# A change to a kernel

A Trainium2 kernel in raw Bass. Each change is traced through the code before it is run; then its result is given, and at the end why.

## The inputs

The reference program's inputs, by name, type and shape:

~~~text
x: float32 [16, 128, 128]
ctx_1024: float32 [16, 128, 128]
mask_Bx1xSxS2_ff0: float32 [16, 1, 128, 128]
L0_attn_Wq: float32 [128, 128]
L0_attn_bq: float32 [128]
L0_attn_Wk: float32 [128, 128]
L0_attn_bk: float32 [128]
L0_attn_Wv: float32 [128, 128]
L0_attn_bv: float32 [128]
L0_attn_Wo: float32 [128, 128]
L0_attn_bo: float32 [128]
L0_attn_Wpk: float32 [128, 128]
L0_attn_bpk: float32 [128]
L0_attn_Wpq: float32 [128, 128]
L0_attn_bpq: float32 [128]
L0_attn_rel_emb: float32 [128, 128]
L0_ffn_w_gate: float32 [352, 128]
L0_ffn_w_up: float32 [352, 128]
L0_ffn_w_down: float32 [128, 352]
L1_attn_w_qkv: float32 [192, 128]
L1_attn_w_out: float32 [128, 64]
L1_xattn_Wq: float32 [8, 8]
L1_xattn_Wk: float32 [8, 8]
L1_xattn_Wv: float32 [8, 8]
L1_xattn_Wo: float32 [128, 128]
L1_xattn_bo: float32 [128]
L1_ffn_in_proj_w: float32 [384, 128]
L1_ffn_in_proj_b: float32 [384]
L1_ffn_out_proj_w: float32 [128, 128]
L1_ffn_out_proj_b: float32 [128]
L1_ffn_ln1_g: float32 [128]
L1_ffn_ln1_b: float32 [128]
L1_ffn_ln2_g: float32 [128]
L1_ffn_ln2_b: float32 [128]
L1_ffn_w_group: float32 [128, 4]
L1_ffn_b_group: float32 [4]
L1_ffn_w_expert: float32 [4, 128, 2]
L1_ffn_b_expert: float32 [4, 2]
L1_ffn_w1: float32 [8, 128, 256]
L1_ffn_b1: float32 [8, 256]
L1_ffn_w2: float32 [8, 256, 128]
L1_ffn_b2: float32 [8, 128]
~~~

## The kernel

This version passes the check below. Parts that the changes do not touch are left out, as marked.

~~~python
from contextlib import ExitStack
import numpy as np
import concourse.bass as bass
from concourse import mybir
ALU = mybir.AluOpType
ACT = mybir.ActivationFunctionType
F32 = mybir.dt.float32
BF16 = mybir.dt.bfloat16
I32 = mybir.dt.int32
AX = mybir.AxisListType
B, S, D = 16, 128, 128
GB = 4
NG = B // GB
NH = 2
JH = GB // NH
H, DH = 16, 8
C = 64
RG = 4
CR = C // RG
FF = 352
QB = 16
NE, EF = 8, 256
HU = H // 2
UH = 2 * JH
CU = 8
US = C // CU
QD = C // 4
PAIRS = [(0, 0), (1, 0), (2, 0), (0, 1), (1, 1), (0, 2)]
ROWS = len(PAIRS) + 3
CAUSAL = -1.0e30
MASKED = -1.0e20
EPS = 1e-5
FIRST = [("WqT", D), ("WkT", D), ("WvT", D), ("WpkT", D), ("WpqT", D), ("rel", D), ("WoT", D),
         ("bq", 1), ("bk", 1), ("bpk", 1), ("bpq", 1), ("bv", D), ("bo", D),
         ("ident", D), ("anti", D), ("hmask", H), ("ones", D), ("qmask", QD * QD), ("smask", 4)]
SECOND = [("decay", D), ("window", D),
          ("A_qkT", D), ("A_kqT", D), ("A_vT", C), ("A_oT", D),
          ("X_q", D), ("X_k", D), ("X_v", D), ("X_oT", D), ("X_bo", D),
# ... lines 39 to 42 left out
EXPERTS = [("E_w1", NE * EF), ("E_w2", 2 * NE * D)]
RAW = [("wgate", 3 * D), ("wup", 3 * D), ("wdown", FF)]
def columns(fields):
    at, out = 0, {}
    for name, n in fields:
        out[name] = (at, n)
        at += n
    return out, at
def group_work(stages):
    work = []
    def add(step, cost, *after):
        work.append((step, cost, after))
# ... lines 55 to 132 left out
BEHIND = (0.0, 6.0, 35.0, 43.0)
HASTE = {"L": -14.5, "R": 1.2, "F": -10.3, "A": 0.0, "X": 0.0, "M": -9.4, "E": 0.0}
LAST = {"L": ("oP",), "R": ("o",), "F": ("d",), "A": ("oP",), "X": ("oP",), "M": ("oP",), "E": ("end",)}
def vector_cost(step):
    s, k, i = step
    if k == "v" and s != "R":
        return 0.0
    if k == "k":
        return 5.0
    if k == "oP" or (s, k) in (("R", "o"), ("F", "d")):
        return 3.2 if s == "M" else 2.6
    return {"p2c": 1.3, "qk": 2.5, "qk0": 1.0, "qk1": 5.0, "nT": 0.4, "s": 0.3, "v": 0.7, "rt": 5.0, "y": 5.3,
            "gu": 2.0 + 12.0 * (i % JH == JH - 1),
            "end": 2.8, "pv": 0.7 * (i % 2), "apv": 1.0 * (i % US == US - 1)}.get(k, 0.0)
def sequence(step):
    s, k, i = step
    if k in ("c2p", "p2c"):
        return 0
    if k in ("qk", "tr", "pv"):
        return i // 2
    if k in ("dots", "apv"):
        return i // US
    if k == "h":
        return JH * (i // (2 * NE))
    halves = k in ("q", "k", "qk0", "qk1", "rt") or (k == "v" and s != "R") or (s, k) == ("E", "cT")
    return JH * i if halves else i
def buffered(steps):
    units = [(s, i) for s, k, i in steps if k in ("qk", "dots")]
    turns = [(s, i) for s, k, i in steps if k == "tr"]
    return {u: n % 2 for n, u in enumerate(units)}, {u: n % 2 for n, u in enumerate(turns)}
# ... lines 163 to 165 left out
    after = {step: a for step, c, a in work}
    follow = {step: [] for step in cost}
    for step, c, a in work:
# ... lines 169 to 171 left out
    def way_to_end(step):
        if step not in way:
            way[step] = cost[step] + vector_cost(step) + max([lag + way_to_end(x) for x, lag in follow[step]], default=0.0)
        return way[step]
# ... lines 176 to 178 left out
    def room(step):
        s, k, i = step
        if k in ("qk", "dots"):
            n = len(scores)
            return n < 2 or (scores[n - 2][0], "apv" if scores[n - 2][0] == "A" else "tr", scores[n - 2][1]) in ended
        n = len(weights)
        return k != "tr" or n < 2 or (weights[n - 2][0], "pv", weights[n - 2][1]) in ended
# ... lines 186 to 189 left out
        step = next(x for x in able if when[x] <= now)
# ... lines 191 to 196 left out
        if step[1] in ("qk", "dots"):
# ... lines 198 to 201 left out
SETUP = [("setup", "rel", 0), ("setup", "rel", 1), ("setup", "pos", 0), ("setup", "pos", 1)] + \
# ... lines 203 to 215 left out
    if k == "end":
        return []
    return [("T", step)]
def half_of(key):
    s, k, i = key
    return i // {"pv": UH, "apv": US * JH, "b2": JH}[k]
class Ring:
    def __init__(self, tiles, full, free, setup, group, choose=None):
        self.tiles, self.full, self.free = tiles, full, free
        self.waited = {}
        first, per, at = [0, 0], [0, 0], {}
        for n, key in enumerate(setup):
            at[key] = (n % 2, first[n % 2])
            first[n % 2] += 1
        self.at = {key: (p, n, 0) for key, (p, n) in at.items()}
        at = {}
        for n, key in enumerate(group):
# ... lines 233 to 236 left out
    def tile(self, key):
        return self.tiles[self.at[key][0]]
    def due(self, eng, sem, g, n, per):
        at = id(eng), id(sem), per
        if n > self.waited.get(at, 0):
            self.waited[at] = n
            yield sem, g * per + n if per else n
    def emptied(self, pe, g, key):
        p, n, per = self.at[key]
        return self.due(pe, self.free[p], g, n + 1, per)
    def filled(self, eng, g, key):
        p, n, per = self.at[key]
        return self.due(eng, self.full[p], g, n + 1, per)
    def taken(self, eng, g, *keys):
        for key in sorted(keys, key=lambda key: -self.at[key][1]):
            p, n, per = self.at[key]
            yield from self.due(eng, self.free[p], g, n + 2, per)
    def full_of(self, key):
        return self.full[self.at[key][0]]
    def free_of(self, key):
        return self.free[self.at[key][0]]
class Signal:
    def __init__(self, sem, keys):
        self.sem, self.keys, self.given = sem, list(keys), 0
        self.at = {key: n + 1 for n, key in enumerate(self.keys)}
    def next(self, key):
        assert self.keys[self.given] == key, (self.keys[self.given], key)
        self.given += 1
        return self.sem
    def count(self, g, *keys):
        return self.sem, g * len(self.keys) + max(self.at[key] for key in keys)
def build(nc, t, stages):
    steps = group_steps(stages)
    score_of, weight_of = buffered(steps)
    xin = {s: n for n, s in enumerate(stages)}
    NX = len(stages)
    with ExitStack() as ctx:
        def sb(name, shape, dt=F32):
            return ctx.enter_context(nc.sbuf_tensor(name, shape, dt))
        def sem(name):
            return ctx.enter_context(nc.semaphore(name))
        def ring(name, width):
            tiles = [ctx.enter_context(nc.psum_tensor(f"ps_{name}{i}", [128, width], F32)) for i in range(2)]
            use = [[key for step in ss for r, key in ring_uses(step) if r == name] for ss in (SETUP, steps)]
            return Ring(tiles, [sem(f"{name}{i}_full") for i in range(2)],
                        [sem(f"{name}{i}_free") for i in range(2)], *use, half_of if name == "P" else None)
        W, T, P = ring("W", 1024), ring("T", 512), ring("P", 512)
        c1, n1 = columns(FIRST)
        c2, n2 = columns(SECOND)
        c3, n3 = columns(RAW)
        wt1, wt2 = sb("weights1", [128, n1]), sb("weights2", [128, n2])
        cb = sb("consts_bf16", [128, 2 * D], BF16)
        identb, causal = cb[:, 0:D], cb[:, D:2 * D]
        def w(name, rows=128):
            if name in c1:
                return wt1[0:rows, c1[name][0]:sum(c1[name])]
            return wt2[0:rows, c2[name][0]:sum(c2[name])]
        ident, ones1 = w("ident"), w("ones", 1)
# ... lines 295 to 304 left out
        PK = sb("pos_key", [128, 2 * S])
        PQ = sb("pos_query", [128, 2 * S])
        V = sb("values", [128, GB, H, DH + 1])
        VA = sb("channel_values", [128, GB, C])
        Sb = [sb(f"scores{i}", [128, 1024]) for i in range(2)]
        ET = [sb(f"weightsT{i}", [128, 1024]) for i in range(2)]
        O = sb("heads_out", [128, GB, D])
        OT = sb("heads_outT", [128, GB, S])
        RES = sb("residual", [128, GB, D])
# ... lines 314 to 316 left out
        small = sb("small", [128, 16 + (H + C + 1) * GB])
# ... lines 318 to 326 left out
        Qexp, Kexp, C2P, P2C = (sb(n, [128, GB * H * S]) for n in ("q_by_head", "k_by_head", "c2p", "p2c"))
# ... lines 328 to 336 left out
        def part(n):
            f_at[0] += n
            return Qexp[:, f_at[0] - n:f_at[0]]
        RH = GB * H * S // NH
# ... lines 341 to 344 left out
        QR = [P2C[:, RH * h:RH * h + RH // 2].bitcast(BF16) for h in range(NH)]
        KR = [P2C[:, RH * h + RH // 2:RH * h + RH].bitcast(BF16) for h in range(NH)]
        n = JH * S
        asplit = [[C2P[:, RH * h + n * i:RH * h + n * i + n] for i in range(7)] for h in range(NH)]
        def parts(h, at):
            at += RH * h
            return C2P[:, at:at + 3 * n // 2].bitcast(BF16).rearrange("p (s f) -> p s f", s=3)
        qpart, kpart = [parts(h, 7 * n) for h in range(NH)], [parts(h, 9 * n) for h in range(NH)]
        VZ = Kexp[:].rearrange("p (j q c) -> p j q c", j=GB, q=QD)
        c4, n4 = columns(EXPERTS)
        experts = Qexp[:, 0:n4]
        ew1, ew2 = (experts[:, c4[n][0]:sum(c4[n])] for n in ("E_w1", "E_w2"))
        HID = [C2P[:, RH * h:RH * h + RH].rearrange("p (i t) -> p i t", i=2 * NE) for h in range(NH)]
# ... lines 358 to 363 left out
        sigs = {}
        def each(*kinds, of=stages):
            return [(s, i) for s, k, i in steps if k in kinds and s in of]
        def signal(name, keys):
            if keys:
                sigs[name] = Signal(sem(name), keys)
# ... lines 370 to 400 left out
        def turned(eng, g, s, h, k="xT"):
            for due in T.taken(eng, g, *[(s, k, j) for j in range(JH * h, JH * h + JH)]):
                eng.wait_ge(*due)
        def half(x, h):
            return x[:, JH * h:JH * h + JH, :]
# ... lines 406 to 410 left out
        def spread_queries(engine, j):
            return engine.tensor_tensor(qexp4[:, j], qT[:, j, :].unsqueeze(1).to_broadcast([128, H, S]),
                                        w("hmask").unsqueeze(2).to_broadcast([128, H, S]), ALU.mult)
        block = ctx.enter_context(nc.Block())
        @block.sync
        def _(sp):
            sp.dma_start(wt1[:], t["weights1"]).then_inc(loaded1, 16)
            sp.dma_start(raw, t["raw"]).then_inc(loaded3, 16)
            sp.dma_start(cb[:], t["consts_bf16"]).then_inc(loadedb, 16)
            def rows(name, g):
                return t[name].rearrange("b t d -> t b d")[:, bass.ds(g * GB, GB), :]
            def load(g):
                sp.dma_start(xs[0][:], rows("x", g)).then_inc(x_loaded, 16)
            def load_context(g):
                sp.dma_start(ctxt[:], rows("ctx", g)).then_inc(ctx_loaded, 16)
            def load_mask(g):
                sp.dma_start(maskt[:], rows("mask", g)).then_inc(mask_loaded, 16)
# ... lines 428 to 434 left out
                def put(dst, row, src):
                    sp.dma_start(dst[row:128:32], src).then_inc(qk_rows_loaded[h], 16)
# ... lines 437 to 444 left out
            def all_of(s):
                return [(s, j) for j in range(GB)]
# ... lines 447 to 473 left out
        def _(pe):
            mm = nc.tensor.matmul
            def fill(g, step):
# ... lines 477 to 483 left out
                if s == "setup":
                    for due in T.emptied(pe, 0, step):
                        pe.wait_ge(*due)
                    o = T.tile(step)
# ... lines 488 to 500 left out
                if k == "xT":
                    o = T.tile(step)
# ... lines 503 to 512 left out
                elif k in ("q", "k"):
                    o = T.tile(step)
# ... lines 515 to 519 left out
                elif k == "v" and s != "R":
                    o = T.tile(step)
# ... lines 522 to 530 left out
                elif k == "c2p":
# ... lines 532 to 535 left out
                    for n in range(16):
                        q = 16 * i + n
                        last = mm(W.tile(step)[:, 64 * n:64 * n + 64], lhsT=PK[:, S - 1 - q:2 * S - 1 - q],
                                  rhs=qexpb[:, :, q], start=True, stop=True)
                    last.then_inc(W.full_of(step), 1)
                elif k == "p2c":
                    if i == 0:
                        pe.wait_ge(*sigs["kexp_ready"].count(g, *[(s, j) for j in range(GB)]))
                    for n in range(16):
                        q = 16 * i + n
                        last = mm(W.tile(step)[:, 64 * n:64 * n + 64], lhsT=PQ[:, S - 1 - q:2 * S - 1 - q],
                                  rhs=kexpb[:, :, q], start=True, stop=True)
                    last.then_inc(W.full_of(step), 1)
                elif k == "qk":
                    o, j = W.tile(step), i // 2
# ... lines 551 to 566 left out
                elif k == "tr":
                    pe.wait_ge(*sigs["probs_ready"].count(g, (s, i)))
                    for b in range(2):
# ... lines 570 to 572 left out
                        for h in range(4):
                            c0 = 512 * b + 128 * h
                            last = pe.transpose(T.tile(key)[:, 128 * h:128 * h + 128], Sb[score_of[s, i]][:, c0:c0 + 128], ident)
                        last.then_inc(T.full_of(key), 1)
                elif k == "pv":
# ... lines 578 to 586 left out
                    for h in range(HU):
                        hh = HU * second + h
                        last = mm(P.tile(key)[:, 9 * hh:9 * hh + 9], lhsT=ET[weight_of[s, i]][:, 128 * h:128 * h + 128],
# ... lines 590 to 592 left out
                elif k == "oT":
# ... lines 594 to 599 left out
                    pe.transpose(T.tile(step)[:, 0:D], O[:, i, :], ident).then_inc(T.full_of(step), 1)
                elif k == "oP":
                    o = T.tile(step)
# ... lines 603 to 610 left out
                elif s == "R":
                    o = T.tile(step)
# ... lines 613 to 627 left out
                elif s == "F":
                    if k == "gu":
                        o = W.tile(step)
                        for due in T.taken(pe, g, (s, "xT", i)):
                            pe.wait_ge(*due)
                        mm(o[:, 0:FF], lhsT=xqT[i], rhs=wgT[:], start=True, stop=True)
                        mm(o[:, 512:512 + FF], lhsT=xqT[i], rhs=wuT[:], start=True, stop=True).then_inc(W.full_of(step), 1)
                    elif k == "hT":
                        o = T.tile(step)
# ... lines 637 to 641 left out
                    else:
                        o = T.tile(step)
# ... lines 644 to 650 left out
                elif s == "A":
                    if k in ("qk0", "qk1"):
                        turned(pe, g, s, i)
                        mm(T.tile(step)[:, 0:JH * S], lhsT=w("A_qkT" if k == "qk0" else "A_kqT"),
                                    rhs=half(xT, i).rearrange("p j t -> p (j t)"), start=True, stop=True) \
                        .then_inc(T.full_of(step), 1)
                    elif k == "dots":
                        j, c0 = i // US, CU * (i % US)
                        o, h = W.tile(step), i // (US * JH)
                        if i % (US * JH) == 0:
                            pe.wait_ge(qk_rows_loaded[h], 16 * 2 * ROWS * (g + 1))
                            pe.wait_ge(loadedb, 16)
                        for b in range(2):
                            mm(o[:, 512 * b:512 * b + 512], lhsT=causal, rhs=identb.unsqueeze(1).to_broadcast([128, 4, 128]),
                               start=True, stop=False, skip_group_check=True)
                            for n in range(4):
                                c = c0 + 4 * b + n
                                p, f = 32 * (c // CR), JH * S * (c % CR) + 128 * (j % JH)
                                last = mm(o[:, 512 * b + 128 * n:512 * b + 128 * n + 128], lhsT=KR[h][p:p + ROWS, f:f + 128],
                                          rhs=QR[h][p:p + ROWS, f:f + 128], start=False, stop=n == 3, skip_group_check=True)
                        last.then_inc(W.full_of(step), 1)
                    elif k == "apv":
                        j, q0 = i // US, CU // 4 * (i % US)
                        key = ("A", "apv", US * j)
                        if q0 == 0:
                            for due in P.emptied(pe, g, key):
                                pe.wait_ge(*due)
                            pe.wait_ge(*sigs["ones_spread"].count(g, (s, j)))
                            pe.wait_ge(*sigs["values_spread"].count(g, (s, j)))
                        for due in W.taken(pe, g, (s, "dots", i)):
                            pe.wait_ge(*due)
                        for b in range(2):
                            last = mm(P.tile(key)[:], lhsT=VZ[:, j, q0 + b, :], rhs=Sb[score_of[s, i]][:, 512 * b:512 * b + 512],
                                      start=q0 + b == 0, stop=q0 + b == QD - 1, skip_group_check=True)
                        if q0 + 2 == QD:
                            last.then_inc(P.full_of(key), 1)
                    else:
                        for due in P.taken(pe, g, (s, "apv", US * i)):
                            pe.wait_ge(*due)
                        pe.transpose(T.tile(step)[:, 0:D], RES[:, i, :], ident).then_inc(T.full_of(step), 1)
                elif s == "E":
                    if k == "rt":
                        o = T.tile(step)
# ... lines 694 to 698 left out
                    elif k == "cT":
                        o = T.tile(step)
# ... lines 701 to 704 left out
                    elif k == "h":
# ... lines 706 to 708 left out
                        mm(T.tile(step)[:, 0:JH * S], lhsT=ew1[:, 128 * f:128 * f + 128],
                                    rhs=half(xT, h).rearrange("p j t -> p (j t)"), start=True, stop=True) \
                        .then_inc(T.full_of(step), 1)
                    elif k == "y":
                        o, key, h, j = W.tile(step), ("E", "b2", i), i // JH, i % JH
                        for due in T.taken(pe, g, *[(s, "h", 2 * NE * (h + 1) - n) for n in (1, 2)], (s, "cT", h)):
                            pe.wait_ge(*due)
                        mm(P.tile(key)[:, 0:D], lhsT=combineT[0:NE, 128 * i:128 * i + 128], rhs=w("E_b2", NE),
                                    start=True, stop=True).then_inc(P.full_of(key), 1)
                        for e in range(NE):
                            for b in range(2):
# ... lines 720 to 736 left out
        def _(act):
            A = nc.scalar.activation
            act.dma_start(wt2[:], t["weights2"]).then_inc(loaded2, 16)
            def take(g, step):
                s, k, i = step
                if s == "setup":
                    if k == "rel":
                        for due in T.filled(act, 0, step):
                            act.wait_ge(*due)
                        ins = nc.scalar.copy(relT[:, i, :], T.tile(step)[:, 0:D])
                        ins.then_inc(T.free_of(step), 1)
                    if k in ("gate", "up", "down"):
                        for due in T.filled(act, 0, step):
                            act.wait_ge(*due)
                        o = T.tile(step)
# ... lines 752 to 758 left out
                if k == "xT":
                    for due in T.filled(act, g, step):
                        act.wait_ge(*due)
                    ins = nc.scalar.copy(xqT[i] if s == "F" else xT[:, i, :], T.tile(step)[:, 0:D])
                    ins.then_inc(T.free_of(step), 1)
                elif k in ("q", "k"):
                    for due in T.filled(act, g, step):
                        act.wait_ge(*due)
                    o = T.tile(step)[:, 0:JH * S]
# ... lines 768 to 776 left out
                elif k == "v" and s != "R":
                    for due in T.filled(act, g, step):
                        act.wait_ge(*due)
                    if s == "A":
                        ins = nc.scalar.copy(half(VA, i), T.tile(step)[:, 0:JH * C].rearrange("p (j c) -> p j c", j=JH))
                    else:
                        ins = nc.scalar.copy(V[:, JH * i:JH * i + JH, :, 0:DH],
                                             T.tile(step)[:, 0:JH * D].rearrange("p (j h d) -> p j h d", j=JH, h=H))
                    ins.then_inc(T.free_of(step), 1)
                elif k == "c2p":
                    for due in W.filled(act, g, step):
                        act.wait_ge(*due)
                    ins = nc.scalar.copy(c2pb[:, :, 16 * i:16 * i + 16], W.tile(step)[:].rearrange("p (q b) -> p b q", q=16))
# ... lines 790 to 798 left out
                elif k == "tr":
                    for b in range(2):
# ... lines 801 to 803 left out
                        ins = nc.scalar.copy(ET[weight_of[s, i]][:, 512 * b:512 * b + 512], T.tile(key)[:])
                        ins.then_inc(T.free_of(key), 1)
                elif k == "oT":
# ... lines 807 to 809 left out
                    ins = nc.scalar.copy(OT[0:n, i, :], T.tile(step)[0:n, 0:D])
                    ins.then_inc(T.free_of(step), 1)
                elif s == "R" and k == "cT":
                    for due in T.filled(act, g, step):
                        act.wait_ge(*due)
                    ins = nc.scalar.copy(ctxT[:, i, :], T.tile(step)[:, 0:D])
                    ins.then_inc(T.free_of(step), 1)
                elif s == "F" and k == "gu":
                    for due in W.filled(act, g, step):
                        act.wait_ge(*due)
                    A(eg[i // JH][:, FF * (i % JH):FF * (i % JH) + FF], W.tile(step)[:, 0:FF], ACT.Exp, scale=-1.0) \
                        .then_inc(sigs["eg_ready"].next((s, i)), 1)
                elif s == "F" and k == "hT":
                    for due in T.filled(act, g, step):
                        act.wait_ge(*due)
                    o = T.tile(step)
                    nc.scalar.copy(hqT[i][:, 0:2 * D], o[:, 0:2 * D]).then_inc(sigs["hqT_part"].next((s, i)), 1)
                    n = FF - 2 * D
                    ins = nc.scalar.copy(hqT[i][0:n, 2 * D:3 * D], o[0:n, 2 * D:3 * D])
                    ins.then_inc(T.free_of(step), 1)
                elif k == "dots":
                    for due in W.filled(act, g, step):
                        act.wait_ge(*due)
                    ins = A(Sb[score_of[s, i]][:], W.tile(step)[:], ACT.Exp)
                    ins.then_inc(W.free_of(step), 1)
                elif s == "E" and k == "rt":
                    act.wait_ge(*sigs["logits_ready"].count(g, (s, i)))
                    A(lexp, ldiff, ACT.Exp).then_inc(sigs["lexp_ready"].next((s, i)), 1)
                elif s == "E" and k == "cT":
                    for due in T.filled(act, g, step):
                        act.wait_ge(*due)
                    n = JH * S
                    ins = nc.scalar.copy(combineT[0:NE, n * i:n * i + n], T.tile(step)[0:NE, 0:n])
                    ins.then_inc(T.free_of(step), 1)
                elif k == "h":
# ... lines 845 to 847 left out
                    ins = A(HID[h][:, f, :], T.tile(step)[:, 0:JH * S], ACT.Relu, bias=w("E_b1")[:, f:f + 1])
# ... lines 849 to 858 left out
        def _(pool):
# ... lines 860 to 864 left out
            def root(g, step):
                pool.wait_ge(*sigs["var_ready"].count(g, step))
                j = step[2]
                nc.gpsimd.tensor_tensor(st[:, j, 9:10], st[:, j, 8:9], halves[:], ALU.pow).then_inc(sigs["rstd_ready"].next(step), 1)
            chain = [0]
            def link(ins, g):
                chain[0] += 1
                ins.then_inc(pool_chain, 1)
                pool.wait_ge(pool_chain, g * 4 * NH + chain[0])
            def help_(g, step):
                s, k, i = step
                if s == "L" and k == "q" and i == q_halves[0]:
                    for due in T.taken(pool, g, step):
                        pool.wait_ge(*due)
                    for j in range(JH * i, JH * i + JH):
                        ins = spread_queries(nc.gpsimd, j)
                    ins.then_inc(sigs["qexp_ready"].next((s, i)), 1)
                if k == "qk" and s in "LX":
                    pool.wait_ge(*sigs["summed"].count(g, (s, i)))
                    n = score_of[s, i]
                    v = Sb[n][:].rearrange("p (h k) -> p h k", h=HU)
                    nc.gpsimd.tensor_tensor(
                        v, v, small[:, 8 * n:8 * n + 8].unsqueeze(2).to_broadcast([128, HU, S]), ALU.subtract).then_inc(sigs["centred"].next((s, i)), 1)
                if s == "A" and k == "qk1":
                    pool.wait_ge(*sigs["kk_ready"].count(g, (s, i)))
                    KK, KRR = asplit[i][5], asplit[i][6]
# ... lines 891 to 895 left out
                    link(nc.gpsimd.tensor_tensor(kr, kr, kp[0:C, 1], ALU.subtract), g)
                    nc.gpsimd.tensor_tensor(kp[0:C, 2], kr, onec, ALU.mult).then_inc(sigs["ksplit_ready"].next((s, i)), 1)
                if s == "A" and k == "v":
                    for due in T.taken(pool, g, step):
                        pool.wait_ge(*due)
                    qm = w("qmask").rearrange("p (q r) -> p q r", q=QD).unsqueeze(3).to_broadcast([128, QD, QD, 4])
                    for j in range(JH * i, JH * i + JH):
                        for give, at, x in (("ones_spread", C, w("ones")[:, 0:C]), ("values_spread", 0, VA[:, j, :])):
                            src = x.rearrange("p (r s) -> p r s", s=4).unsqueeze(1).to_broadcast([128, QD, QD, 4])
                            nc.gpsimd.tensor_tensor(
                                VZ[:, j, :, at:at + C].rearrange("p q (r s) -> p q r s", s=4), src, qm, ALU.mult).then_inc(sigs[give].next((s, j)), 1)
                if step in sigs["var_ready"].at:
                    root(g, step)
            with pool.Fori(0, NG) as g:
# ... lines 910 to 912 left out
        def _(dve):
            v = nc.vector
            chain = [0]
            def link(ins):
                chain[0] += 1
                ins.then_inc(dve_chain, 1)
                dve.wait_ge(dve_chain, chain[0])
            def quantise(dst, src, n, give=None):
                nb = n // QB
                a, r1, t1, q1 = (x[:, 0:n] for x in (f1, f2, f3, f4))
                amax, sc, rs = (fsm[:, JH * FF // QB * i:JH * FF // QB * i + nb] for i in range(3))
                def blocks(x):
                    return x.rearrange("p (b q) -> p b q", q=QB)
                def spread(x):
                    return x.unsqueeze(2).to_broadcast([128, nb, QB])
# ... lines 928 to 941 left out
                give(v.scalar_tensor_tensor(dst.bitcast(I32), src.bitcast(I32), -2 ** 31, a.bitcast(I32),
                                            ALU.bitwise_and, ALU.bitwise_or))
            def normalise(g, step, res, out, gain=None, give=None):
                j = step[2]
                link(v.bn_stats(st[:, j, 0:6], res))
                link(v.bn_aggr(st[:, j, 6:8], st[:, j, 0:6]))
                ins = v.tensor_scalar(st[:, j, 8:9], st[:, j, 7:8], EPS, None, ALU.add)
                ins.then_inc(sigs["var_ready"].next(step), 1)
                dve.wait_ge(*sigs["rstd_ready"].count(g, step))
                dst = out if gain is None else res
# ... lines 952 to 956 left out
                if give:
                    ins.then_inc(sigs["x_ready"].next(give), 1)
                else:
                    link(ins)
            def setup():
                dve.wait_ge(loaded1, 16)
                dve.wait_ge(loaded2, 16)
                dve.wait_ge(set_pool, 3)
                v.tensor_scalar(scal[:, 0:1], w("bq"), float(qscale["L"]), None, ALU.mult).then_inc(set_bias, 1)
                v.tensor_scalar(scal[:, 2:3], w("M_bq"), float(qscale["M"]), None, ALU.mult).then_inc(set_bias, 1)
                for i, dst in enumerate((PK, PQ)):
                    step = ("setup", "pos", i)
                    for due in T.filled(dve, 0, step):
                        dve.wait_ge(*due)
                    ins = v.tensor_scalar(dst[:, 63:191] if i == 0 else dst[:, 64:192], T.tile(step)[:, 0:D],
# ... lines 972 to 977 left out
                    hi = lo + D
                    v.tensor_copy(dst[:, hi:2 * S], dst[:, hi - 1:hi].to_broadcast([128, 2 * S - hi])).then_inc(set_pext, 1)
                dve.wait_ge(loaded3, 16)
                for name, buf in (("wgate", Sb[0][:, 0:384]), ("wup", Sb[0][:, 512:896])):
                    for i in range(3):
                        quantise(buf[:, D * i:D * i + D], raw[:, c3[name][0] + D * i:c3[name][0] + D * i + D], D, lambda ins: ins.then_inc(set_q, 1))
                quantise(Sb[1][:, 0:FF], raw[:, c3["wdown"][0]:n3], FF, lambda ins: ins.then_inc(set_q, 1))
            def work(g, step):
                s, k, i = step
                if s == "L" and k == "q" and i == q_halves[1]:
                    for due in T.taken(dve, g, step):
                        dve.wait_ge(*due)
                    for j in range(JH * i, JH * i + JH):
                        ins = spread_queries(v, j)
                    ins.then_inc(sigs["qexp_late_ready"].next((s, i)), 1)
                elif s in "LXM" and k == "k":
                    for due in T.taken(dve, g, step):
                        dve.wait_ge(*due)
                    for j in range(JH * i, JH * i + JH):
                        v.tensor_tensor(
                            kexp4[:, j], kT[:, j, :].unsqueeze(1).to_broadcast([128, H, S]),
                            w("hmask").unsqueeze(2).to_broadcast([128, H, S]), ALU.mult).then_inc(sigs["kexp_ready"].next((s, j)), 1)
                elif k == "p2c":
                    for due in W.filled(dve, g, step):
                        dve.wait_ge(*due)
                    ins = v.tensor_copy(p2cb[:, :, 16 * i:16 * i + 16], W.tile(step)[:].rearrange("p (q b) -> p b q", q=16))
# ... lines 1004 to 1006 left out
                elif k == "qk" and s in "LXM":
# ... lines 1008 to 1017 left out
                    ps = W.tile(step)[:].rearrange("p (h k) -> p h k", h=HU)
# ... lines 1019 to 1023 left out
                    else:
# ... lines 1025 to 1028 left out
                        for due in W.taken(dve, g, step):
                            dve.wait_ge(*due)
                        v.tensor_reduce(mx, sc, AX.X, ALU.max).then_inc(sigs["summed"].next((s, i)), 1)
                elif k == "pv" and i % 2:
                    j, key = i // 2, (s, "pv", i - 1)
                    for due in P.filled(dve, g, key):
                        dve.wait_ge(*due)
                    o = P.tile(key)[:, 0:9 * H].rearrange("p (h d) -> p h d", h=H)
# ... lines 1037 to 1041 left out
                elif k == "apv" and i % US == US - 1:
# ... lines 1043 to 1046 left out
                    o = P.tile(key)[:].rearrange("p (n i) -> p n i", n=4)
                    res = RES[:, j, :]
                    link(v.tensor_scalar(res, o[:, 0, :], w("smask")[:, 0:1], None, ALU.mult))
                    for n in range(1, 4):
                        ins = v.scalar_tensor_tensor(res, o[:, n, :], w("smask")[:, n:n + 1], res, ALU.mult, ALU.add)
# ... lines 1052 to 1054 left out
                elif k == "nT":
                    for due in T.filled(dve, g, step):
                        dve.wait_ge(*due)
                    r = small[:, 80 + C * i:80 + C + C * i]
                    link(v.reciprocal(r, T.tile(step)[:, C:2 * C]))
                    ins = v.tensor_tensor(O[:, i, 0:C], T.tile(step)[:, 0:C], r, ALU.mult)
                    ins.then_inc(T.free_of(step), 1)
                elif k == "oP" or (s, k) in (("R", "o"), ("F", "d")):
                    for due in T.filled(dve, g, step):
# ... lines 1064 to 1066 left out
                    ins = v.tensor_tensor(RES[:, i, :], T.tile(step)[:, 0:D], xs[xin[s]][:, i, :], ALU.add)
# ... lines 1068 to 1073 left out
                elif s == "R" and k == "s":
                    for due in T.filled(dve, g, step):
                        dve.wait_ge(*due)
                    ins = v.tensor_tensor(O[:, i, :], T.tile(step)[:, 0:D], w("decay"), ALU.mult)
                    ins.then_inc(T.free_of(step), 1)
                elif s == "R" and k == "v":
# ... lines 1080 to 1082 left out
                    link(v.tensor_scalar(r, T.tile(step)[:, 0:1], -1.0, 1.0, ALU.mult, ALU.max))
                    ins = v.tensor_tensor(r, T.tile(step)[:, 0:1], r, ALU.max)
# ... lines 1085 to 1087 left out
                    link(v.reciprocal(r, r))
                    v.tensor_scalar(OT[:, i, :], ctxt[:, i, :], r, None, ALU.mult).then_inc(sigs["cv_ready"].next((s, i)), 1)
                elif s == "F" and k == "xT" and i % JH == 0:
                    if xin[s]:
# ... lines 1092 to 1094 left out
                    quantise(xq[i // JH], xs[xin[s]][:, i:i + JH, :].rearrange("p j d -> p (j d)"), JH * D,
                             lambda ins: ins.then_inc(sigs["xq_ready"].next((s, i // JH)), 1))
                elif s == "F" and k == "gu":
                    o, h = W.tile(step), i // JH
# ... lines 1099 to 1111 left out
                    if i % JH == JH - 1:
                        quantise(hq[h], eg[h], JH * FF, lambda ins: ins.then_inc(sigs["hq_ready"].next((s, h)), 1))
                elif s == "A" and k == "qk0":
                    for due in T.filled(dve, g, step):
                        dve.wait_ge(*due)
                    o = T.tile(step)[:, 0:JH * S]
# ... lines 1118 to 1123 left out
                elif s == "A" and k == "qk1":
                    for due in T.filled(dve, g, step):
                        dve.wait_ge(*due)
                    o = T.tile(step)[:, 0:JH * S]
                    QM, Q8, CMX, CMN, AR, KK = asplit[i][0:6]
                    v.tensor_copy(KK[0:C], o[0:C]).then_inc(sigs["kk_ready"].next((s, i)), 1)
                    ins = v.tensor_scalar(Q8[C:2 * C], o[C:2 * C], 0.125, None, ALU.mult)
                    ins.then_inc(T.free_of(step), 1)
# ... lines 1132 to 1145 left out
                    link(v.tensor_tensor(AR, AR, qpart[i][:, 1], ALU.subtract))
                    v.tensor_copy(qpart[i][:, 2], AR).then_inc(sigs["qsplit_ready"].next((s, i)), 1)
                elif s == "E" and k == "rt":
                    for due in T.filled(dve, g, step):
                        dve.wait_ge(*due)
                    ins = v.tensor_copy(logits, T.tile(step)[:, 0:12 * JH])
# ... lines 1152 to 1154 left out
                    L = logits.rearrange("p (j n) -> p j n", j=JH)
# ... lines 1156 to 1162 left out
                    link(v.tensor_tensor(de[:, :, :, 0], le[:, :, :, 0], em4, ALU.subtract))
                    v.tensor_tensor(de[:, :, :, 1], le[:, :, :, 1], em4, ALU.subtract).then_inc(sigs["logits_ready"].next((s, i)), 1)
                    oh4 = oh.rearrange("p (j n) -> p j n", j=JH)
                    EO = eo.rearrange("p (j g e) -> p j g e", j=JH, e=2)
# ... lines 1167 to 1173 left out
                    X = lexp.rearrange("p (j n) -> p j n", j=JH)
# ... lines 1175 to 1183 left out
                    ins = v.tensor_tensor(cm[:, :, :, 1], EO[:, :, :, 1], em4, ALU.mult)
                    ins.then_inc(sigs["combine_ready"].next((s, i)), 1)
                    dve.wait_ge(*sigs["combine_ready"].count(g, (s, i)))
                elif s == "E" and k == "y":
# ... lines 1188 to 1190 left out
                    ins = v.tensor_tensor(res, P.tile(key)[:, 0:D], xs[xin[s]][:, i, :], ALU.add)
# ... lines 1192 to 1196 left out
                    for e in range(NE):
                        ins = v.scalar_tensor_tensor(res, W.tile(step)[:, D * e:D * e + D], combine[:, i, e:e + 1], res,
# ... lines 1199 to 1218 left out
def shape_constants():
    at = np.arange(S)
    out = {"ident": np.eye(D), "anti": np.eye(D)[::-1], "ones": np.ones((128, D)),
           "hmask": (at[:, None] // DH == np.arange(H)[None, :]), "E_rank": np.tile(np.arange(4, 0, -1), (128, 1)),
           "window": np.where(abs(at[:, None] - at[None, :]) <= 64, MASKED / np.sqrt(float(D)), 0.0)}
    out["qmask"] = np.tile(np.eye(QD).reshape(1, -1), (128, 1))
    out["smask"] = (np.arange(128)[:, None] % 4 == np.arange(4)[None, :])
    dm = np.where(at[:, None] >= at[None, :], 0.96875 ** (at[None, :] - at[:, None]).astype(np.float64), 0.0)
    dm = dm / np.sqrt(dm.sum(axis=1)) / np.sqrt(float(D))
    out["decay"] = dm.T
    return {n: a.astype(np.float32) for n, a in out.items()}
STAGES = "LRFAXME"
def kernel(**inputs):
# ... lines 1232 to 1236 left out
    def pack(fields, parts):
        at, n = columns(fields)
        out = np.zeros((128, n), f32)
        for name, (c, width) in at.items():
            x = parts[name]
            x = x.reshape(-1, 1) if x.ndim == 1 and width == 1 else np.atleast_2d(x)
            assert x.shape[1] == width, name
            out[0:x.shape[0], c:c + width] = x
        return out
    def rows3(x):
        out = np.zeros((3 * 128, D), f32)
        out[0:x.shape[0]] = x
        return out.reshape(3, 128, D).transpose(1, 0, 2).reshape(128, 3 * D)
    def by_head(x):
        out = np.zeros((D, D), f32)
        for h in range(H):
            out[DH * h:DH * h + DH, DH * h:DH * h + DH] = x.T
        return out
    def wide(x):
        return np.broadcast_to(x, (128, D))
# ... lines 1257 to 1279 left out
    p["E_b2"] = a[e + "b2"]
    bf = ml_dtypes.bfloat16
    at = np.arange(S)
    consts = np.concatenate([np.eye(D), np.where(at[None, :] > at[:, None], CAUSAL, 0.0)], 1).astype(bf)
    arrays = {"weights1": pack(FIRST, p), "weights2": pack(SECOND, p), "consts_bf16": consts, "raw": pack(RAW, p),
              "experts": pack(EXPERTS, p),
              "ones_rows": np.ones((RG, CR * JH * S), bf),
# ... lines 1287 to 1289 left out
    t = {n: nc.dram_tensor("in_" + n, x.shape, mybir.dt.from_np(x.dtype), kind="ExternalInput").ap() for n, x in arrays.items()}
    t["out"] = nc.dram_tensor("out_0", (B, S, D), F32, kind="ExternalOutput").ap()
    t["q_rows"] = nc.dram_tensor("q_rows", (NH, 3, 2 * C, JH * S), BF16).ap()
    t["k_rows"] = nc.dram_tensor("k_rows", (NH, 3, C, JH * S), BF16).ap()
# ... lines 1294 to 1297 left out
~~~

## The check

Each version is built for the chip and then run in the instruction-level simulator with its race detector on. The run must end, and the outputs must be finite and agree with the reference within bounds. A version can fail by a data race, a semaphore race, a deadlock, NaN or inf, wrong values, a read of memory that it has not written, or a refusal by the build. The simulator fills memory that was never written with NaN and refuses most reads of bytes that still belong to an earlier tile.

## Change 1, to the kernel above

~~~diff
--- before.py
+++ after.py
@@ -32,7 +32,7 @@
 EPS = 1e-5
 FIRST = [("WqT", D), ("WkT", D), ("WvT", D), ("WpkT", D), ("WpqT", D), ("rel", D), ("WoT", D),
          ("bq", 1), ("bk", 1), ("bpk", 1), ("bpq", 1), ("bv", D), ("bo", D),
-         ("ident", D), ("anti", D), ("hmask", H), ("ones", D), ("qmask", QD * QD), ("smask", 4)]
+         ("ident", D), ("anti", D), ("hmask", H), ("ones", D), ("turnmask", QD * RG), ("smask", 4)]
 SECOND = [("decay", D), ("window", D),
           ("A_qkT", D), ("A_kqT", D), ("A_vT", C), ("A_oT", D),
           ("X_q", D), ("X_k", D), ("X_v", D), ("X_oT", D), ("X_bo", D),
@@ -216,6 +216,8 @@
     if k == "end":
         return []
     return [("T", step)]
+def quad_of(unit, b):
+    return 2 * (unit % 2) + b, 4 * (unit // 2)
 def half_of(key):
     s, k, i = key
     return i // {"pv": UH, "apv": US * JH, "b2": JH}[k]
@@ -350,7 +352,7 @@
             at += RH * h
             return C2P[:, at:at + 3 * n // 2].bitcast(BF16).rearrange("p (s f) -> p s f", s=3)
         qpart, kpart = [parts(h, 7 * n) for h in range(NH)], [parts(h, 9 * n) for h in range(NH)]
-        VZ = Kexp[:].rearrange("p (j q c) -> p j q c", j=GB, q=QD)
+        VZ = Kexp[:].rearrange("p (j n) -> p j n", j=GB)[:, :, 0:32 * QD].rearrange("p j (q c) -> p j q c", q=QD)
         c4, n4 = columns(EXPERTS)
         experts = Qexp[:, 0:n4]
         ew1, ew2 = (experts[:, c4[n][0]:sum(c4[n])] for n in ("E_w1", "E_w2"))
@@ -655,24 +657,28 @@
                                     rhs=half(xT, i).rearrange("p j t -> p (j t)"), start=True, stop=True) \
                         .then_inc(T.full_of(step), 1)
                     elif k == "dots":
-                        j, c0 = i // US, CU * (i % US)
+                        j = i // US
                         o, h = W.tile(step), i // (US * JH)
                         if i % (US * JH) == 0:
                             pe.wait_ge(qk_rows_loaded[h], 16 * 2 * ROWS * (g + 1))
                             pe.wait_ge(loadedb, 16)
-                        for b in range(2):
-                            mm(o[:, 512 * b:512 * b + 512], lhsT=causal, rhs=identb.unsqueeze(1).to_broadcast([128, 4, 128]),
-                               start=True, stop=False, skip_group_check=True)
-                            for n in range(4):
-                                c = c0 + 4 * b + n
-                                p, f = 32 * (c // CR), JH * S * (c % CR) + 128 * (j % JH)
-                                last = mm(o[:, 512 * b + 128 * n:512 * b + 128 * n + 128], lhsT=KR[h][p:p + ROWS, f:f + 128],
+                        bank = [o[:, 512 * b:512 * b + 512].rearrange("p (c q) -> p c q", c=4) for b in range(2)]
+                        for n in range(4):
+                            for b in range(2):
+                                at = 32 * ((n + b) % 4)
+                                mm(bank[b][:, :, at:at + 32], lhsT=causal[at:at + 32, :],
+                                   rhs=identb[at:at + 32, at:at + 32].unsqueeze(1).to_broadcast([32, 4, 32]),
+                                   start=n == 0, stop=False, skip_group_check=True)
+                        for n in range(4):
+                            for b in range(2):
+                                strip, c = quad_of(i % US, b)
+                                p, f = 32 * strip, JH * S * (c + n) + 128 * (j % JH)
+                                last = mm(bank[b][:, n, :], lhsT=KR[h][p:p + ROWS, f:f + 128],
                                           rhs=QR[h][p:p + ROWS, f:f + 128], start=False, stop=n == 3, skip_group_check=True)
                         last.then_inc(W.full_of(step), 1)
                     elif k == "apv":
-                        j, q0 = i // US, CU // 4 * (i % US)
-                        key = ("A", "apv", US * j)
-                        if q0 == 0:
+                        j, key = i // US, ("A", "apv", US * (i // US))
+                        if i % US == 0:
                             for due in P.emptied(pe, g, key):
                                 pe.wait_ge(*due)
                             pe.wait_ge(*sigs["ones_spread"].count(g, (s, j)))
@@ -680,9 +686,11 @@
                         for due in W.taken(pe, g, (s, "dots", i)):
                             pe.wait_ge(*due)
                         for b in range(2):
-                            last = mm(P.tile(key)[:], lhsT=VZ[:, j, q0 + b, :], rhs=Sb[score_of[s, i]][:, 512 * b:512 * b + 512],
-                                      start=q0 + b == 0, stop=q0 + b == QD - 1, skip_group_check=True)
-                        if q0 + 2 == QD:
+                            strip, c = quad_of(i % US, b)
+                            last = mm(P.tile(key)[32 * strip:32 * strip + 32, :], lhsT=VZ[:, j, RG * strip + c // 4, :],
+                                      rhs=Sb[score_of[s, i]][:, 512 * b:512 * b + 512],
+                                      start=c == 0, stop=c == CR - 4, skip_group_check=True)
+                        if i % US == US - 1:
                             last.then_inc(P.full_of(key), 1)
                     else:
                         for due in P.taken(pe, g, (s, "apv", US * i)):
@@ -898,12 +906,12 @@
                 if s == "A" and k == "v":
                     for due in T.taken(pool, g, step):
                         pool.wait_ge(*due)
-                    qm = w("qmask").rearrange("p (q r) -> p q r", q=QD).unsqueeze(3).to_broadcast([128, QD, QD, 4])
+                    qm = w("turnmask").rearrange("p (q r) -> p q r", q=QD).unsqueeze(3).to_broadcast([128, QD, RG, 4])
                     for j in range(JH * i, JH * i + JH):
-                        for give, at, x in (("ones_spread", C, w("ones")[:, 0:C]), ("values_spread", 0, VA[:, j, :])):
-                            src = x.rearrange("p (r s) -> p r s", s=4).unsqueeze(1).to_broadcast([128, QD, QD, 4])
+                        for give, at, x in (("ones_spread", 4, w("ones")[:, 0:C]), ("values_spread", 0, VA[:, j, :])):
+                            src = x.rearrange("p (q s) -> p q s", s=4).unsqueeze(2).to_broadcast([128, QD, RG, 4])
                             nc.gpsimd.tensor_tensor(
-                                VZ[:, j, :, at:at + C].rearrange("p q (r s) -> p q r s", s=4), src, qm, ALU.mult).then_inc(sigs[give].next((s, j)), 1)
+                                VZ[:, j].rearrange("p q (r s) -> p q r s", s=8)[:, :, :, at:at + 4], src, qm, ALU.mult).then_inc(sigs[give].next((s, j)), 1)
                 if step in sigs["var_ready"].at:
                     root(g, step)
             with pool.Fori(0, NG) as g:
@@ -1055,9 +1063,10 @@
                 elif k == "nT":
                     for due in T.filled(dve, g, step):
                         dve.wait_ge(*due)
-                    r = small[:, 80 + C * i:80 + C + C * i]
-                    link(v.reciprocal(r, T.tile(step)[:, C:2 * C]))
-                    ins = v.tensor_tensor(O[:, i, 0:C], T.tile(step)[:, 0:C], r, ALU.mult)
+                    r = small[:, 80 + C * i:80 + C + C * i].rearrange("p (q s) -> p q s", s=4)
+                    both = T.tile(step)[:, 0:2 * C].rearrange("p (q s) -> p q s", s=8)
+                    link(v.reciprocal(r, both[:, :, 4:8]))
+                    ins = v.tensor_tensor(O[:, i, 0:C].rearrange("p (q s) -> p q s", s=4), both[:, :, 0:4], r, ALU.mult)
                     ins.then_inc(T.free_of(step), 1)
                 elif k == "oP" or (s, k) in (("R", "o"), ("F", "d")):
                     for due in T.filled(dve, g, step):
@@ -1221,7 +1230,7 @@
     out = {"ident": np.eye(D), "anti": np.eye(D)[::-1], "ones": np.ones((128, D)),
            "hmask": (at[:, None] // DH == np.arange(H)[None, :]), "E_rank": np.tile(np.arange(4, 0, -1), (128, 1)),
            "window": np.where(abs(at[:, None] - at[None, :]) <= 64, MASKED / np.sqrt(float(D)), 0.0)}
-    out["qmask"] = np.tile(np.eye(QD).reshape(1, -1), (128, 1))
+    out["turnmask"] = np.tile((np.arange(QD)[:, None] % RG == np.arange(RG)[None, :]).reshape(1, -1), (128, 1))
     out["smask"] = (np.arange(128)[:, None] % 4 == np.arange(4)[None, :])
     dm = np.where(at[:, None] >= at[None, :], 0.96875 ** (at[None, :] - at[:, None]).astype(np.float64), 0.0)
     dm = dm / np.sqrt(dm.sum(axis=1)) / np.sqrt(float(D))
~~~

### Trace

1. The hunks, in order.
- `FIRST`: `("qmask", QD * QD)` (256 columns) becomes `("turnmask", QD * RG)` (64 columns); `weights1` shrinks by 192 columns.
- New `quad_of(unit, b)` returns (strip, first channel in the strip).
- `VZ` becomes a [128, GB, 16, 32] view over the first 512 of each 2048 columns of `Kexp`.
- `dots`: the full causal matmul becomes four K=32 pieces per bank, the two banks alternate, and channels are renumbered; this touches both banks of a `W` tile.
- `apv`: M falls from 128 to 32, output goes to P partitions 32*strip onward, with new start/stop and signal conditions.
- Pool spread: layout 8r+s, mask `turnmask`, signals `ones_spread` and `values_spread`.
- `nT`: reads values and sums at stride 8.
- `shape_constants`: array `turnmask`.

2. `turnmask`: `np.arange(QD)[:, None] % RG == np.arange(RG)` has shape 16x4, flattened to 64 and tiled to 128 rows. `pack` asserts `x.shape[1] == width`, and 64 = 16*4. The printed uses of `qmask` are all replaced. The filling of `p` inside `kernel` is left out. The tile is loaded whole by `sp.dma_start(wt1[:], ...)`, so the new name's bytes have a writer. Offsets come from `columns` on both sides.

3. `VZ` size: 8192 columns in `Kexp` / GB=4 gives 2048 per j; `0:32 * QD` is 0:512, split q=16, c=32. The bytes are a subset of the old view, so the pool's writes reach nothing new in `Kexp`. The order against earlier readers of `Kexp` partly rests on left-out lines, but no printed wait was removed there.

4. Is all of `VZ` written before the PE reads it? The output is `VZ[:, j].rearrange("p q (r s) -> p q r s", s=8)[:, :, :, at:at + 4]`, shape [128,16,4,4]. at=4 writes the ones and at=0 the values, so every r block of 8 columns is covered, with zeros where the mask is 0. The two writes are disjoint. `pe.wait_ge` on both signals stays at `i % US == 0`, and the number of increments per j is still one each. No unwritten element remains.

5. Are the pool operands legal? src is `x.rearrange("p (q s) -> p q s", s=4).unsqueeze(2)` broadcast over r: free steps 4, 0, 1 with counts 16, 4, 4, three dimensions. The mask merges to two (64 elements, then step 0). The output merges to (8,64),(1,4). The Trainium skill's DVE operand page describes the tensor-tensor form as three 3-D patterns, and src has three free dimensions. All operands are in SBUF, as GpSimd requires. The shapes match.

6. `quad_of` by hand for US=8: unit 0 gives (0,0),(1,0); unit 1 gives (2,0),(3,0); unit 2 gives (0,4),(1,4); unit 5 gives (2,8),(3,8); unit 7 gives (2,12),(3,12). Sixteen distinct quads cover 64 channels. In `dots`, p = 32*strip and f = 256*(c+n) + 128*(j%2), with c+n at most 15, so f+128 ends at 4096 at most. This is the old `c // CR`, `c % CR` addressing of `KR` and `QR`. `qk_rows_loaded[h]` is still awaited at the first unit of the half, and it covers all strips.

7. Causal pieces. The old result is out[m, q] = causal[q, m]. The new piece at rows at..at+31 gives out[m, c, at+q'] = causal[at+q', m], written at `bank[b][:, :, at:at + 32]`. For b=0, at = 0, 32, 64, 96; for b=1, at = 32, 64, 96, 0. Each bank is covered once: 4 pieces of 4*32 = 128 columns. lhsT and rhs both start at partition `at`, with 32 rows. Masked entries get -1e30 and others 0, as before.

8. Do the start flags lose a piece? Only n=0 has start=True, and it is the first matmul into each bank. It clears the bits of that bank for all four quadrants (M=128). Pieces n=1..3 find clear bits on their own columns, overwrite, and set them. The four `start=False` score matmuls then add on set bits. No second start falls in the bank, so no stale data and no lost mask arise.

9. Row tiles. The PSUM page of the Trainium skill says two TensorE writes from different row tiles into one bank and quadrant can collide. The causal order is b0 row 0, b1 row 1, b0 row 1, b1 row 2, b0 row 2, b1 row 3, b0 row 3, b1 row 0. Bank 0's next row tile is always one that bank 1 has just used, so neighbours in flight are in different banks. Then the scores: at even units b0 takes row 0, which the last piece used, and this chains too. At odd units strip 2 writes bank 0 while the row 3 piece of bank 0 may still be streaming, with only one matmul between; strip 3 into bank 1 follows row 0 in the same way. Neither pair has a semaphore. The old code had a K=128 causal matmul using all rows before each bank's scores, so this exposure is new. Program order and in-order completion keep the sums right; what remains is a possible simultaneous bank access on the chip. No printed line shows whether the simulator counts accesses of one queue as a conflict. This stays open as a risk.

10. `last.then_inc(W.full_of(step), 1)` sits on the matmul n=3, b=1. The TensorE page says matmuls complete in program order even across tiles, so this covers bank 0 as well. ACT's `Exp` waits through `W.filled`. The emptied wait for `W` would be in the left-out head of `fill`, which is not altered.

11. `apv`: lhsT is `VZ[:, j, RG * strip + c // 4, :]`, [128, 32]; the output is P[32*strip : 32*strip+32, 0:512], one bank. Start partitions 0, 32, 64, 96 are legal column tiles. Unit 0 starts strips 0 and 1, unit 1 starts strips 2 and 3. A start clears only the quadrant written (M=32), so unit 1 does not disturb strips 0 and 1. Stops are at c=12, units 6 and 7. All K are 128, so different column tiles share a bank without the row-tile hazard. The fill signal fires at `i % US == US - 1`, on strip 3, the last matmul issued. One increment per j, as before (`q0 + 2 == QD` was unit 7 too).

12. Values. The lhsT of quad q is nonzero only in block r = q % 4, so P row 32*(q//4) + 8*(q%4) + s = 8q+s holds the sum over keys of V[4q+s] times E for each n; row 8q+4+s holds the sum of E. Other quads of the strip add zero, since E is finite. DVE keeps n by `smask`, p % 4 == n: both 8q+s and 8q+4+s give s. Check q=5, s=2: value row 42, 42 % 4 = 2, strip 1; the score bank holds channel 16+4+2 = 22 = 4*5+2. It agrees.

13. `nT`: after the transpose, columns 8q+s are values and 8q+4+s are sums. `both[:, :, 4:8]` goes to the reciprocal, `both[:, :, 0:4]` is the numerator, and the output `O[:, i, 0:C]` at 4q+s is the channel order that the old code gave. r is 64 columns of `small`, ending at 336 of 340. The `link` between reciprocal and multiply is kept. Only one input is in PSUM. No view is out of bounds.

14. Weighing. Layout, flags, signal counts and addresses agree at the first, middle and last units. The riskiest access is the odd unit's first score matmul into bank 0 on row tile 2, behind a causal piece on row tile 3. For its value it is closed by in-order completion and by `start=False` onto set bits; as a bank conflict it is possible but not certain. If it were counted, the result would be a data race. The forecast is that the version passes.

Verdict before the run: it passes the check (chance of passing: 70 in 100).

### Result

The version failed with a data race.

~~~text
PsumBankConflict: PSUM bank conflict (core 0): PE WRITE(ps_W0) and the earlier PE WRITE(ps_W0) both use PSUM bank 0, partitions 0-31, and nothing orders them: the earlier instruction is PE instruction #574 and engine PE is only synchronized with PE instructions through #570. PSUM collision: two Tensor Engine matmuls from different row tiles (stationary operands at SBUF partitions 0 and 32, tiling mode 32x128) write the same PSUM bank quadrant (partitions 0-127 and 0-127) without ordering. The PE array runs different row tiles of one tiling mode concurrently; on trn2 this is NRT error 1004 (PSUM_COLLISION) at 4 or more fp32 columns per matmul and silently wrong sums at 1-2 columns.
Prior Instruction I-1178 :  PE Matmult wait:S[consts_loaded]>=16 out=[dt.float32@ps_W0_set:[[1024, 128], [128, 4], [1, 32]]] in=[dt.bfloat16@consts_bf16_set:[[256, 32], [0, 4], [1, 32]], dt.bfloat16@consts_bf16_set+128:[[256, 32], [1, 128]]] start_tensor_calc=True stop_tensor_calc=False tile_size=(32, 128) tile_position=(0, 0) 
Current Instruction I-1180 :  PE Matmult out=[dt.float32@ps_W0_set+32:[[1024, 128], [128, 4], [1, 32]]] in=[dt.bfloat16@consts_bf16_set+8224:[[256, 32], [0, 4], [1, 32]], dt.bfloat16@consts_bf16_set+8320:[[256, 32], [1, 128]]] start_tensor_calc=False stop_tensor_calc=False tile_size=(32, 128) tile_position=(32, 0) 
~~~

## Trying a fix

The message names two causal pieces of one bank. I-1178 (`n == 0`, `b == 0`) uses rows 0-31 at `tile_position=(0, 0)`; I-1180 (`n == 1`, `b == 0`) reads `identb` at 8224 = 32*256+32, so rows 32-63, at `(32, 0)`. Both write `ps_W0` bank 0 on 128 partitions. The earlier write is PE #574, while PE is synchronized only through #570. One matmul into bank 1 between them orders nothing, so step 9's alternation does not help. The line `at = 32 * ((n + b) % 4)` set it off, with the 32-row operands. The odd units' step from piece to score has the same slip. A repair must let each bank see one row tile per unit: the mask in one 128-row matmul, then scores on a single strip. Waits between pieces would leave four row tiles per bank.

~~~diff
--- before.py
+++ after.py
@@ -664,10 +664,7 @@
                             pe.wait_ge(loadedb, 16)
                         bank = [o[:, 512 * b:512 * b + 512].rearrange("p (c q) -> p c q", c=4) for b in range(2)]
-                        for n in range(4):
-                            for b in range(2):
-                                at = 32 * ((n + b) % 4)
-                                mm(bank[b][:, :, at:at + 32], lhsT=causal[at:at + 32, :],
-                                   rhs=identb[at:at + 32, at:at + 32].unsqueeze(1).to_broadcast([32, 4, 32]),
-                                   start=n == 0, stop=False, skip_group_check=True)
+                        for b in range(2):
+                            mm(o[:, 512 * b:512 * b + 512], lhsT=causal, rhs=identb.unsqueeze(1).to_broadcast([128, 4, 128]),
+                               start=True, stop=False, skip_group_check=True)
                         for n in range(4):
                             for b in range(2):
~~~

Each bank now gets one 128-row mask matmul, as in the passing kernel, then four scores on the one strip that `quad_of` gives it; the other strip writes the other bank. The next use of a tile comes after its release, so no two row tiles should meet in a bank. No count or space changes. The risk is a fault hidden behind the first: `apv` on column tiles, the pool layout and `nT` come later, though by hand they agree. Chance of passing: 88 in 100.

The patched version passed the check.

The run confirms that the mask as one 128-row matmul per bank cures the conflict and that the later steps pass; the patched version was not run on a chip. The split of the mask into 32-row pieces is given up; alternating strips and `apv` stay. "A repair must let each bank see one row tile" is too strong: a real wait also orders two row tiles. That a tile's release precedes reuse rests partly on left-out lines.

## Why change 1 failed

The PSUM page decides the case: two TensorE writes from different row tiles of one tiling mode into one bank and quadrant need synchronization, disjoint columns or not. Before the change the mask matmul took all 128 rows, and the four channels of a bank shared one `c // CR`, hence one strip.

A chip could be harmed too: for such writes at the same time that page records an error or silently wrong sums. This kernel on a chip: not run.

The trace in hindsight. Step 9 went wrong. It cited the right rule and then wrote "neighbours in flight are in different banks", as if one matmul in between ordered the pair. Its own list has bank 0 on row 0, then bank 0 on row 1, with no semaphore, which is the reported pair.

It also said that the order chains at even units. There the last bank 0 piece has n=3, so at=96, and the first score uses row 0: the same unordered change of row tile. The patched version has none of these pairs, the odd-unit ones included.

Steps 9 and 14 held that completion in order keeps the sums right and called the risk merely possible. The PSUM page records an error or silently wrong sums for such writes despite that order. That page and the `at` formula settled the case before the run. Step 14 also named the wrong access as the riskiest: the odd unit's first score matmul, while the reported pair lies among the causal pieces, which every unit issues before its scores. Step 14 named a data race, but the forecast was a pass.

To carry over. When matmuls use fewer than all 128 rows of the array, list for each PSUM bank and quadrant the row tile of every write. Two different row tiles of one tiling mode in one bank and quadrant need a real wait or an explicit drain between them; an intervening matmul to another bank, or disjoint columns, is neither.
